# A change to a kernel

A Trainium2 kernel in raw Bass. Each change is traced through the code before it is run; then its result is given, and at the end why.

## The inputs

From the reference program:

~~~python
kernel_name = 'mk_seq_postln_d1_jaxref_r4_444ed0'
_drawn_inputs = setup_inputs
def setup_inputs(seed: int=0):
    np.random.seed(seed)
    _w = jnp.asarray
    def _L0_attn_setup():
        import jax, jax.numpy as jnp
        import numpy as np
        STAGES = 3
        CAUSAL = True
        def sine_positional_encoding(T, D, dtype=jnp.float32):
            pos = jnp.arange(T, dtype=dtype)[:, None]
            i = jnp.arange(D)[None, :]
            angle = pos / jnp.power(jnp.asarray(10000.0, dtype), (2 * (i // 2)).astype(dtype) / D)
            return jnp.where(i % 2 == 0, jnp.sin(angle), jnp.cos(angle))
        key = jax.random.key(seed)
        kX, kWp, kbp, kWf, kbf = jax.random.split(key, 5)
        B, T, D = (4, 1024, 256)
        X = jax.random.normal(kX, (B, T, D), dtype=jnp.float32)
        Wp = jax.random.normal(kWp, (D, (STAGES + 1) * D), dtype=jnp.float32) / np.sqrt(D)
        bp = jnp.zeros(((STAGES + 1) * D,), dtype=jnp.float32)
        Wf = jax.random.normal(kWf, (D, STAGES * D), dtype=jnp.float32) / np.sqrt(D)
        bf = jnp.zeros((STAGES * D,), dtype=jnp.float32)
        return {'X': X, 'Wp': Wp, 'bp': bp, 'Wf': Wf, 'bf': bf}
    _L0_attn_in = _L0_attn_setup()
    def _L0_ffn_setup():
        import jax, jax.numpy as jnp
        import numpy as np
        DIM = 256
        HIDDEN = 768
        SCALE = 1.0 / 127.0
        def _dequant(w_int, dtype):
            return w_int.astype(dtype) * jnp.asarray(SCALE, dtype)
        key = jax.random.key(seed)
        k_x, k_g, k_u, k_d = jax.random.split(key, 4)
        x = jax.random.normal(k_x, (4, 512, DIM), dtype=jnp.float32)
        w_gate = jax.random.randint(k_g, (HIDDEN, DIM), -127, 128, dtype=jnp.int32)
        w_up = jax.random.randint(k_u, (HIDDEN, DIM), -127, 128, dtype=jnp.int32)
        w_down = jax.random.randint(k_d, (DIM, HIDDEN), -127, 128, dtype=jnp.int32)
        return {'x': x, 'w_gate': w_gate, 'w_up': w_up, 'w_down': w_down}
    _L0_ffn_in = _L0_ffn_setup()
    _d = {'L0_attn_X': _L0_attn_in['X'], 'L0_attn_Wp': _L0_attn_in['Wp'], 'L0_attn_bp': _L0_attn_in['bp'], 'L0_attn_Wf': _L0_attn_in['Wf'], 'L0_attn_bf': _L0_attn_in['bf'], 'L0_ffn_w_gate': _L0_ffn_in['w_gate'], 'L0_ffn_w_up': _L0_ffn_in['w_up'], 'L0_ffn_w_down': _L0_ffn_in['w_down']}
    _x0 = _d['L0_attn_X']
    _d['L0_attn_X'] = jax.random.normal(jax.random.fold_in(jax.random.key(seed), 1), (4, 2048, 256), dtype=_x0.dtype)
    del _x0
    return _d
def setup_inputs(seed=0):
    import zlib
    import numpy as np
    out = dict(_drawn_inputs(seed))
    spreads = {'L0_attn_bp': (0.0, 0.1), 'L0_attn_bf': (0.0, 0.1)}
    factors = {}
    for name, (base, spread) in spreads.items():
        noise = np.random.default_rng([zlib.crc32(name.encode()), seed]).standard_normal(out[name].shape)
        drawn = base * np.exp(spread * noise) if base else spread * noise
        out[name] = jnp.asarray(drawn.astype(out[name].dtype))
    for name, factor in factors.items():
        out[name] = (out[name] * factor).astype(out[name].dtype)
    return out
~~~

## The kernel

This version passes the check below. Parts that the changes do not touch are left out, as marked.

~~~python
from contextlib import ExitStack
import numpy as np
import concourse.bass as bass
from concourse import mybir
F32 = mybir.dt.float32
F16 = mybir.dt.float16
I32 = mybir.dt.int32
F32R = mybir.dt.float32r
ALU = mybir.AluOpType
ACT = mybir.ActivationFunctionType
P = 128
NB, T, D = 4, 2048, 256
NS = 3
NA = T // P
NG, CG = 4, 64
W = NB * CG
NU = NS * NG
NE = NA - 1
NQ, CQ = 8, 8
QW = CQ * NB
NSUB, CS = 4, 16
TSLOT = 3
XTS = 3
XSS = 3
KT = D // P
NL = 2 * P
HID = 768
HM = HID // P
NTOK = NB * P
NSEG = 4
EPS = 1e-5
BSC = 2.0 ** -3
XS = 2.0 ** 10
HS = 2.0 ** -2
QS = 1.0 / 127.0
def program(nc, XT, X, WP, BP, WF, BFC, BFR, POSR, EF, EI, STEP, SEL, ONES, IDENT, WGT, WUT, WDT, OUT):
    fscr_ap = nc.dram_tensor("filter_rows", [NS * D, NL * 2], F16).ap()
    gate_ap = nc.dram_tensor("gates", [NS * NG, P, NA, W], F32).ap()
    y3_ap = nc.dram_tensor("attn_out", [NG, P, NA * W], F32).ap()
    with ExitStack() as ctx:
        def sb(name, shape, dt=F32, scope=ctx):
            return scope.enter_context(nc.sbuf_tensor(name, shape, dt))
        def sem(name):
            return ctx.enter_context(nc.semaphore(name))
# ... lines 45 to 48 left out
        bank = [ctx.enter_context(nc.psum_tensor(f"bank{i}", [P, 512], F32)) for i in range(8)]
# ... lines 50 to 56 left out
        ones = sb("ones", [P, P])
        pb = sb("pb", [P, 2, W], F16)
        nrm = sb("nrm", [P, NG, NSEG])
        ebits = sb("ebits", [P, 1], I32)
# ... lines 61 to 66 left out
        sq_done = sem("sq_done")
        with ExitStack() as scratch:
# ... lines 69 to 78 left out
            junk = sb("junk", [P, NA // NSEG, W], F16, scratch)
# ... lines 80 to 94 left out
            proj_used = sem("proj_used")
            with nc.Block() as block:
                @block.sync
                def _(sp):
                    sp.dma_start(wf[:], WF).then_inc(s_wf, 16)
                    sp.dma_start(posr[:], POSR).then_inc(s_wf, 16)
                    sp.dma_start(bfc[:], BFC).then_inc(s_wf, 16)
                    for a in range(XTS):
                        sp.dma_start(xt[:, a], XT[:, :, a]).then_inc(xt_in[a], 16)
                    sp.wait_ge(f_rows, 6)
                    sp.dma_start(fscr_ap.rearrange("(m p) l -> p m l", p=P),
                                 frow[:].rearrange("p m l h -> p m (l h)")).then_inc(f_stored, 16)
                    for a in range(NA):
                        if a + XTS < NA:
                            sp.wait_ge(x_lo, 2 * NB * (a + 1))
                            sp.dma_start(xt[:, a % XTS], XT[:, :, a + XTS]).then_inc(xt_in[a % XTS], 16)
                        sp.wait_ge(proj_used, NB * (a + 1))
                        sp.dma_start(gate_ap[:, :, a].rearrange("n p w -> p n w"),
                                     st[:, a % 2].rearrange("p s g w -> p (s g) w")).then_inc(g_out[a % 2], 16)
                    sp.wait_ge(f_stored, 16)
                @block.tensor
                def _(pe):
                    pe.wait_ge(s_wf, 48)
                    for m in range(6):
                        for h in range(2):
                            mm = pe.matmul(bank[m][:, 0:P], wf[:, h, m * P:(m + 1) * P], posr[:, turned(m // 2), h, :],
                                           start=(h == 0), stop=(h == 1))
                        mm.then_inc(f_done, 1)
                    pe.wait_ge(wp_lo, 1)
                    pe.wait_ge(f_tmp, 6)
                    for n in range(NA * NB):
                        if n >= 4:
                            pe.wait_ge(proj_used, n - 3)
                        for half in range(2):
                            pe.wait_ge(x_lo, 2 * n + half + 1)
                            for k in range(KT):
                                for q, (hx, hw) in enumerate(((0, 0), (0, 1), (1, 0))):
                                    mm = pe.matmul(bank[n % 4 * 2 + half][:, :], xs[:, n % XSS, half, hx, k, :],
                                                   wps[:, hw, k, half * 512:(half + 1) * 512],
                                                   start=(k == 0 and q == 0), stop=(k == KT - 1 and q == 2))
                            mm.then_inc(proj_done, 1)
                @block.scalar
                def _(act):
                    act.dma_start(wp, WP).then_inc(wp_in, 16)
                    act.dma_start(bp[:], BP.partition_broadcast(P)).then_inc(bp_in, 16)
                    for m in range(6):
                        act.wait_ge(f_tmp, m + 1)
                        act.wait_ge(f_zero, 1)
                        nc.scalar.activation(frow[:, m, taps(m), 0], ftmp[:, m * P:(m + 1) * P], ACT.Copy).then_inc(f_hi, 1)
                    act.wait_ge(wp_in, 16)
                    nc.scalar.activation(wps[:, 0], wp, ACT.Copy).then_inc(wp_hi, 1)
                    def squares(s):
                        act.wait_ge(proj_used, NB * (4 * s + 4))
                        for g in range(NG):
                            if NG * s + g:
                                act.wait_ge(sq_done, NG * s + g)
                            nc.scalar.activation(junk[:], y[:, g, 4 * s:4 * s + 4, :], ACT.Square,
                                                 accum_out=nrm[:, g, s:s + 1]).then_inc(sq_done, 1)
                    for a in range(NA):
                        for b in range(NB):
                            n = a * NB + b
                            if b == 0:
                                act.wait_ge(xt_in[a % XTS], (a // XTS + 1) * 16)
                            if n >= XSS:
                                act.wait_ge(proj_done, 2 * (n - XSS) + 2)
                            for half, src in enumerate((xt[:, a % XTS, :, b, ::-1], xt[:, a % XTS, :, b, :])):
                                nc.scalar.activation(xs[:, n % XSS, half, 0], src, ACT.Copy).then_inc(x_hi, 1)
                        if a == 1:
                            act.dma_start(ef[:], EF).then_inc(s_tab, 16)
                            act.dma_start(ei[:], EI).then_inc(s_tab, 16)
                            act.dma_start(step[:], STEP).then_inc(s_tab, 16)
                            act.dma_start(sel[:], SEL).then_inc(s_tab, 16)
                            act.dma_start(bfr[:], BFR.partition_broadcast(P // 2)).then_inc(s_tab, 16)
                            act.dma_start(ones[:], ONES).then_inc(s_ones, 16)
                        if a == 2:
                            act.wait_ge(s_wf, 48)
                            for i in range(NS):
                                sign_a = -1.0 if turned(i) else 1.0
                                for r, j, h, sign in ((0, 0, 0, sign_a), (0, 1, 1, 1.0), (1, 0, 1, -1.0), (1, 1, 0, sign_a)):
                                    nc.scalar.activation(
                                        wfx[:, i * NG:(i + 1) * NG, r, j, :],
                                        wf[:, h, i * D:(i + 1) * D].rearrange("p (u c) -> p u c", c=CG),
                                        ACT.Copy, scale=sign)
                        if a % 4 == 1 and a > 1:
                            squares(a // 4 - 1)
                    squares(NSEG - 1)
                @block.vector
                def _(dve):
                    for m in range(0, 6, 4):
                        nc.vector.memset(frow[:, m:m + 2, 0:P - 1, :], 0.0)
                        nc.vector.memset(frow[:, m:m + 2, NL - 1:NL, :], 0.0)
                    nc.vector.memset(frow[:, 2:4, P:NL, :], 0.0).then_inc(f_zero, 1)
                    dve.wait_ge(s_wf, 48)
                    for m in range(6):
                        dve.wait_ge(f_done, m + 1)
                        nc.vector.tensor_scalar(ftmp[:, m * P:(m + 1) * P], bank[m][:, 0:P],
                                                bfc[:, m:m + 1], None, ALU.add).then_inc(f_tmp, 1)
                    for m in range(6):
                        dve.wait_ge(f_hi, m + 1)
                        nc.vector.tensor_tensor(frow[:, m, taps(m), 1], ftmp[:, m * P:(m + 1) * P],
                                                frow[:, m, taps(m), 0], ALU.subtract).then_inc(f_rows, 1)
                    dve.wait_ge(wp_hi, 1)
                    nc.vector.tensor_tensor(wps[:, 1], wp, wps[:, 0].bitcast(F32), ALU.subtract).then_inc(wp_lo, 1)
                    dve.wait_ge(bp_in, 16)
                    for a in range(NA):
                        s = a % 2
                        if a >= 2:
                            dve.wait_ge(g_out[s], a // 2 * 16)
                        if a == 1:
                            dve.wait_ge(wp_lo, 1)
                        for b in range(NB):
                            n = a * NB + b
                            lo, hi = bank[n % 4 * 2], bank[n % 4 * 2 + 1]
                            dve.wait_ge(proj_done, 2 * n + 1)
                            nc.vector.tensor_tensor(
                                y[:, :, a, :].rearrange("p g (c b) -> p g c b", b=NB)[:, :, :, b],
                                lo[:, 0:D].rearrange("p (g c) -> p g c", g=NG),
                                bp[:, 0:D].rearrange("p (g c) -> p g c", g=NG), ALU.add)
                            nc.vector.tensor_tensor(
                                st[:, s, 1].rearrange("p g (c b) -> p (g c) b", b=NB)[:, :, b],
                                lo[:, D:2 * D], bp[:, D:2 * D], ALU.add)
                            dve.wait_ge(proj_done, 2 * n + 2)
                            nc.vector.tensor_tensor(
                                st[:, s, 0::2].rearrange("p s g (c b) -> p s (g c) b", b=NB)[:, :, :, b],
                                hi[:, :].rearrange("p (s d) -> p s d", s=2),
                                bp[:, 2 * D:4 * D].rearrange("p (s d) -> p s d", s=2), ALU.add).then_inc(proj_used, 1)
                @block.gpsimd
                def _(pool):
                    nc.gpsimd.memset(pb[:], 0.0)
                    for n in range(NA * NB):
                        xtn = xt[:, n // NB % XTS, :, n % NB]
                        for half, src in enumerate((xtn[:, :, ::-1], xtn)):
                            pool.wait_ge(x_hi, 2 * n + half + 1)
                            nc.gpsimd.tensor_tensor(xs[:, n % XSS, half, 1], src, xs[:, n % XSS, half, 0].bitcast(F32),
                                                    ALU.subtract).then_inc(x_lo, 1)
        yh = sb("yh", [P, 2, NA, W], F16)
        yl = sb("yl", [P, 2, NA, W], F16)
        gate = sb("gate", [P, NA, W])
        toep = sb("toep", [P, TSLOT, CS, 2 * P], F16)
        prod = sb("prod", [P, 2, 2, 2, W])
        gz = sb("gz", [P, 3, 2, W])
        pv = sb("pv", [P // 2, W])
        b_toep, b_state, b_copy, b_out, b_pre = bank[0:2], bank[2], bank[3:5], bank[5:7], bank[7]
        toep_in = [sem(f"toep_in{k}") for k in range(TSLOT)]
        gate_in = [sem(f"gate_in{k}") for k in range(4)]
        norm_done = sem("norm_done")
        ebits_ready = sem("ebits_ready")
        scale_ready = sem("scale_ready")
        yh_ready = sem("yh_ready")
        yl_ready = sem("yl_ready")
        toep_done = sem("toep_done")
        toep_out = sem("toep_out")
        pre_done = sem("pre_done")
        pv_ready = sem("pv_ready")
        pb_hi = sem("pb_hi")
# ... lines 250 to 256 left out
        gated = sem("gated")
        y3_out = [sem(f"y3_out{k}") for k in range(4)]
        def scale(u):
            return scl[:, u % 3:u % 3 + 1].bitcast(F32)
        def unscale(u):
            return iscl[:, u % 3:u % 3 + 1].bitcast(F32)
        with nc.Block() as block:
            @block.sync
            def _(sp):
                def load_filter(s):
                    u, j = s // NSUB, s % NSUB
                    i, g = u // NG, u % NG
                    src = bass.AP(tensor=fscr_ap.tensor, offset=(i * D + g * CG + j * CS) * (2 * NL),
                                  ap=[[2, P], [2 * NL, CS], [1, 2 * P]])
                    sp.dma_start(toep[:, s % TSLOT], src).then_inc(toep_in[s % TSLOT], 16)
                def load_gate(u, q):
                    sp.dma_start(gate[:, 4 * q:4 * q + 4], gate_ap[u, :, 4 * q:4 * q + 4]).then_inc(gate_in[q], 16)
                for s in range(TSLOT):
                    load_filter(s)
                sp.wait_ge(g_out[0], NA // 2 * 16)
                sp.wait_ge(g_out[1], NA // 2 * 16)
                for q in range(4):
                    load_gate(0, q)
                for u in range(-1, NU):
                    for j in range(4):
                        s = NSUB * (u + 1) + j
                        if s + TSLOT < NU * NSUB:
                            sp.wait_ge(toep_done, 2 * s + 2)
                            load_filter(s + TSLOT)
                        if 0 <= u < NU - 1:
                            if u < NU - NG:
                                sp.wait_ge(sq_done, NG * NSEG + u * NSEG + j + 1)
                            else:
                                sp.wait_ge(gated, u * NA + 4 * j + 4)
                            load_gate(u + 1, j)
                        if u >= NU - NG:
                            g = u % NG
                            sp.wait_ge(gated, u * NA + 4 * j + 4)
                            sp.dma_start(y3_ap[g].rearrange("p (a w) -> p a w", w=W)[:, 4 * j:4 * j + 4],
                                         y[:, g, 4 * j:4 * j + 4]).then_inc(y3_out[j], 16)
                for q in range(4):
                    sp.wait_ge(y3_out[q], NG * 16)
            @block.tensor
            def _(pe):
                def state(u, k):
                    n = u * NE + k
                    e0 = k if turned(u // NG) else NA - 1 - k
                    if k == 0:
                        pe.wait_ge(yl_ready, NQ * (u + 1))
                    if n >= 1:
                        pe.wait_ge(st_copied, n)
                    for q, (e, v) in enumerate(((0, yh), (0, yl), (2, yh))):
                        for h in range(2):
                            mm = pe.matmul(b_state[:, h * W:(h + 1) * W], ef[:, e0, e + h, :], v[:, u % 2, k, :],
                                           start=(k == 0 and q == 0 and h == 0),
                                           stop=(k == NE - 1 and q == 2), skip_group_check=True)
                    mm.then_inc(st_done, 1)
                def toeplitz(u, q, part):
                    m = u * NQ + q
                    s = u * NSUB + q // 2
                    if part == 0:
                        if q % 2 == 0:
                            pe.wait_ge(toep_in[s % TSLOT], (s // TSLOT + 1) * 16)
                        pe.wait_ge(yl_ready, m + 1)
                        if m >= 2:
                            pe.wait_ge(toep_out, m - 1)
                    for c in range(part * CQ // 2, (part + 1) * CQ // 2):
                        lag = toep[:, s % TSLOT, q % 2 * CQ + c, :].rearrange("p (t h) -> p h t", h=2)
                        cols = slice((q * CQ + c) * NB, (q * CQ + c + 1) * NB)
                        dst = b_toep[m % 2][:, c * 64:(c + 1) * 64]
                        pe.matmul(dst, lag[:, 0], yh[:, u % 2, :, cols], start=True, stop=False)
                        pe.matmul(dst, lag[:, 0], yl[:, u % 2, :, cols], start=False, stop=False)
                        mm = pe.matmul(dst, lag[:, 1], yh[:, u % 2, :, cols], start=False, stop=True)
                    if part == 1:
                        mm.then_inc(toep_done, 1)
                def prefix(u, p):
                    pe.wait_ge(yl_ready, u * NQ + 2 * p + 2)
                    if p == 0 and u >= 1:
                        pe.wait_ge(pv_ready, u)
                    cols = slice(p * W // 4, (p + 1) * W // 4)
                    for a in range(NE):
                        for v in (yh, yl):
                            mm = pe.matmul(b_pre[:, cols], step[:, a, :], v[:, u % 2, a, cols],
                                           start=(a == 0 and v is yh), stop=(a == NE - 1 and v is yl))
                    if p == 3:
                        mm.then_inc(pre_done, 1)
                def norm(u):
                    pe.wait_ge(sq_done, NG * NSEG if u < NG else NG * NSEG + (u - NG + 1) * NSEG)
                    for s in range(NSEG):
                        mm = pe.matmul(b_pre[:, W:W + 1], ones[:], nrm[:, u % NG, s:s + 1],
                                       start=(s == 0), stop=(s == NSEG - 1))
                    mm.then_inc(norm_done, 1)
                def readout(u, a):
                    n = u * NE + a - 1
                    e0 = NA - 1 - a if turned(u // NG) else a
                    dst = b_out[n % 2][:, 0:W]
                    if n >= 2:
                        pe.wait_ge(z_done, n - 1)
                    if a == 1:
                        pe.wait_ge(pb_ready, u + 1)
                    pe.matmul(dst, sel[:, a, :], pb[:, u % 2, :], start=True, stop=False)
                    pe.wait_ge(gz_ready, n + 1)
                    for h in range(2):
                        mm = pe.matmul(dst, ei[:, h, e0 * P:(e0 + 1) * P], gz[:, n % 3, h, :],
                                       start=False, stop=(h == 1))
                    mm.then_inc(r_done, 1)
                pe.wait_ge(s_ones, 16)
                pe.wait_ge(s_tab, 80)
                norm(0)
                pe.wait_ge(ebits_ready, 1)
                for u in range(-1, NU + 1):
                    for k in range(NA):
                        if 0 <= u < NU and k < NE:
                            state(u, k)
                        if k == 0 and 0 <= u < NU:
                            toeplitz(u, NQ - 1, 1)
                        if u + 1 < NU:
                            if k % 2:
                                toeplitz(u + 1, k // 2, 0)
                            elif k:
                                toeplitz(u + 1, k // 2 - 1, 1)
                            if k == 7:
                                if u + 2 < NU:
                                    pe.wait_ge(ebits_ready, u + 3)
                            if k % 4 == 3:
                                prefix(u + 1, k // 4)
                        if k == 5 and u + 2 < NU:
                            if u >= 0:
                                pe.wait_ge(pv_ready, u + 1)
                            norm(u + 2)
                        if k >= 2 and 0 <= u < NU:
                            readout(u, k - 1)
                        if k == 0 and u >= 1:
                            readout(u - 1, NA - 1)
            @block.scalar
            def _(act):
                def copy(u, k):
                    n = u * NE + k
                    act.wait_ge(st_done, n + 1)
                    if n >= 2:
                        act.wait_ge(mult_done, n - 1)
                    nc.scalar.copy(b_copy[n % 2][:, :], b_state[:, :]).then_inc(st_copied, 1)
                def high(u, q):
                    if q == 0:
                        act.wait_ge(scale_ready, u + 1)
                        if u >= 2:
                            act.wait_ge(st_done, (u - 1) * NE)
                    cols = slice(q * QW, (q + 1) * QW)
                    nc.scalar.activation(yh[:, u % 2, :, cols], y[:, u % NG, :, cols], ACT.Copy,
                                         scale=scale(u)).then_inc(yh_ready, 1)
                def evacuate(u, q):
                    m = u * NQ + q
                    act.wait_ge(toep_done, m + 1)
                    nc.scalar.activation(
                        y[:, u % NG, :, q * QW:(q + 1) * QW].rearrange("p a (c b) -> p c a b", b=NB),
                        b_toep[m % 2][:, :].rearrange("p (c a b) -> p c a b", c=CQ, b=NB), ACT.Copy,
                        scale=unscale(u)).then_inc(toep_out, 1)
                def square(u, s):
                    act.wait_ge(gated, u * NA + 4 * s + 4)
                    nc.scalar.activation(gate[:, 4 * s:4 * s + 4], y[:, u % NG, 4 * s:4 * s + 4], ACT.Square,
                                         accum_out=nrm[:, u % NG, s:s + 1]).then_inc(sq_done, 1)
                for u in range(-1, NU + 1):
                    for k in range(NA):
                        if 0 <= u < NU and k < NE:
                            copy(u, k)
                        if k % 2 == 0 and u + 1 < NU:
                            high(u + 1, k // 2)
                        if k % 2 and k >= 3 and u + 1 < NU:
                            evacuate(u + 1, (k - 3) // 2)
                        if k == 1 and 0 <= u < NU:
                            evacuate(u, NQ - 1)
                        if k == 0 and 0 <= u < NU:
                            act.wait_ge(pv_ready, u + 1)
                            nc.scalar.activation(pb[0:64, u % 2], pv[:], ACT.Copy).then_inc(pb_hi, 1)
                        if k in (6, 10, 14) and 0 <= u < NU - NG:
                            square(u, (k - 6) // 4)
                        if k == 2 and 0 <= u - 1 < NU - NG:
                            square(u - 1, 3)
            @block.vector
            def _(dve):
                def factors(u):
                    dve.wait_ge(norm_done, u + 1)
                    nc.vector.tensor_scalar(ebits[:], b_pre[:, W:W + 1].bitcast(I32), 24, None,
                                            ALU.logical_shift_right).then_inc(ebits_ready, 1)
                    dve.wait_ge(ebits_ready, u + 1)
                    k = u % 3
                    nc.vector.tensor_scalar(scl[:, k:k + 1], ebits[:], -float(1 << 23), float(199 << 23),
                                            ALU.mult, ALU.add)
                    nc.vector.tensor_scalar(iscl[:, k:k + 1], ebits[:], float(1 << 23), float(55 << 23),
                                            ALU.mult, ALU.add).then_inc(scale_ready, 1)
                def multiply(u, k):
                    n = u * NE + k
                    dve.wait_ge(st_copied, n + 1)
                    if n >= 2:
                        dve.wait_ge(gz_ready, n - 1)
                    nc.vector.tensor_tensor(
                        prod[:, n % 2].rearrange("p r j (c b) -> p r j c b", b=NB),
                        b_copy[n % 2][:, :].rearrange("p (r c b) -> p r c b", r=2, b=NB).unsqueeze(2).broadcast_to(
                            [P, 2, 2, CG, NB]),
                        wfx[:, u].unsqueeze(4).broadcast_to([P, 2, 2, CG, NB]), ALU.mult).then_inc(mult_done, 1)
                def gather(u, a):
                    n = u * NE + a - 1
                    if a == 1:
                        dve.wait_ge(toep_out, NQ * (u + 1))
                    dve.wait_ge(r_done, n + 1)
                    nc.vector.scalar_tensor_tensor(
                        out=y[:, u % NG, a, :], in0=b_out[n % 2][:, 0:W], scalar=unscale(u),
                        in1=y[:, u % NG, a, :], op0=ALU.mult, op1=ALU.add).then_inc(z_done, 1)
                def low(u, q):
                    dve.wait_ge(yh_ready, u * NQ + q + 1)
                    cols = slice(q * QW, (q + 1) * QW)
                    nc.vector.scalar_tensor_tensor(
                        out=yl[:, u % 2, :, cols], in0=y[:, u % NG, :, cols], scalar=scale(u),
                        in1=yh[:, u % 2, :, cols], op0=ALU.mult, op1=ALU.subtract).then_inc(yl_ready, 1)
                factors(0)
                dve.wait_ge(scale_ready, 1)
                for u in range(-1, NU + 1):
                    for k in range(NA):
                        if 0 <= u < NU and k < NE:
                            multiply(u, k)
                        if k == 1 and 0 <= u < NU:
                            dve.wait_ge(pb_hi, u + 1)
                            nc.vector.tensor_tensor(pb[32:64, u % 2], pv[32:64, :], pb[32:64, u % 2],
                                                    ALU.subtract).then_inc(pb_ready, 1)
                        if k == 0 and u >= 1:
                            gather(u - 1, NA - 1)
                        if k >= 2 and 0 <= u < NU:
                            gather(u, k - 1)
                        if k == 0 and 0 <= u < NU:
                            i, g = u // NG, u % NG
                            dve.wait_ge(pre_done, u + 1)
                            nc.vector.scalar_tensor_tensor(
                                out=pv[:].rearrange("p (c b) -> p c b", b=NB),
                                in0=b_pre[0:64, 0:W].rearrange("p (c b) -> p c b", b=NB), scalar=BSC,
                                in1=bfr[:, i * D + g * CG:i * D + (g + 1) * CG].unsqueeze(2).broadcast_to(
                                    [P // 2, CG, NB]), op0=ALU.mult, op1=ALU.mult).then_inc(pv_ready, 1)
                        if k % 2 == 0 and u + 1 < NU:
                            if k == 0:
                                dve.wait_ge(scale_ready, u + 2)
                            low(u + 1, k // 2)
                        if k == 6 and u + 2 < NU:
                            factors(u + 2)
            @block.gpsimd
            def _(pool):
                def combine(u, k):
                    n = u * NE + k
                    pool.wait_ge(mult_done, n + 1)
                    if n >= 3:
                        pool.wait_ge(r_done, n - 2)
                    nc.gpsimd.tensor_tensor(gz[:, n % 3], prod[:, n % 2, 0], prod[:, n % 2, 1],
                                            ALU.add).then_inc(gz_ready, 1)
                def apply(u, a):
                    if a == 0:
                        pool.wait_ge(toep_out, NQ * (u + 1))
                    else:
                        pool.wait_ge(z_done, u * NE + a)
                    if a % 4 == 0:
                        pool.wait_ge(gate_in[a // 4], (u + 1) * 16)
                    nc.gpsimd.tensor_tensor(y[:, u % NG, a, :], y[:, u % NG, a, :], gate[:, a, :],
                                            ALU.mult).then_inc(gated, 1)
                for u in range(NU + 1):
                    for k in range(NA):
                        if u < NU and k < NE:
                            combine(u, k)
                        if k == 0 and u >= 1:
                            apply(u - 1, NA - 1)
                        if k >= 1 and u < NU:
                            apply(u, k - 1)
    with ExitStack() as ctx:
        def sb(name, shape, dt=F32):
            return ctx.enter_context(nc.sbuf_tensor(name, shape, dt))
        def sem(name):
            return ctx.enter_context(nc.semaphore(name))
        def psum(name):
            return ctx.enter_context(nc.psum_tensor(name, [P, 512], F32))
# ... lines 532 to 589 left out
        def _(sp):
            for par in range(2):
                sp.sem_inc(out_done[par], 16)
            def load(k, par):
                sp.dma_start(ya[:, par], yview[:, bass.ds(k, 1)].rearrange("p o g w -> p (o g) w")).then_inc(ya_in[par], 16)
                sp.dma_start(xr[:, par], xview[:, bass.ds(k, 1)].rearrange("p o b d -> p (o b) d")).then_inc(xr_in[par], 16)
            load(0, 0)
            sp.wait_ge(xr_in[0], 16)
            load(1, 1)
            sp.dma_start(wi[:, 2].rearrange("p (k h) -> p k h", k=HM), WDT).then_inc(w_in[2], 16)
            for k in range(3):
                sp.wait_ge(x1_ready, k + 1)
                load(k + 2, k % 2)
            def store(k, par):
                sp.wait_ge(oo_ready, k * NB + NB + 1)
                sp.dma_start(oview[:, bass.ds(k, 1)].rearrange("p o b d -> p (o b) d"), oo[:, par]).then_inc(out_done[par], 16)
            with sp.Fori(0, NA // 2 - 3) as kk:
                for par in range(2):
                    k = kk * 2 + par
                    sp.wait_ge(x1_ready, k + 4)
                    load(k + 5, 1 - par)
                    store(k, par)
            for k in range(NA - 6, NA):
                if k + 5 < NA:
                    sp.wait_ge(x1_ready, k + 4)
                    load(k + 5, 1 - k % 2)
                store(k, k % 2)
            sp.wait_ge(out_done[0], (NA // 2 + 1) * 16)
            sp.wait_ge(out_done[1], (NA // 2 + 1) * 16)
# ... lines 619 to 628 left out
        def add_x(eng, r2):
            eng.tensor_tensor(x1[:, r2].rearrange("p b (g c) -> p b g c", g=NG),
                              ya[:, r2].rearrange("p g (c b) -> p b g c", b=NB),
                              xr[:, r2].rearrange("p b (g c) -> p b g c", g=NG), ALU.add).then_inc(x1_ready, 1)
        def count1(k):
            return 3 if first(k) else k * 2 + 2
# ... lines 635 to 637 left out
        def _(pe):
            def transposes(k, r3):
# ... lines 640 to 642 left out
                for t in range(KT):
                    for b in range(NB):
                        mm = pe.transpose(b_t[t][:, b * P:(b + 1) * P], x1n[:, r3, b, t * P:(t + 1) * P], ident[:])
                    mm.then_inc(tr_done, 1)
            def gate_up(k, r2, m):
                for wt, bk, free, done in ((wg, b_g, sg_ready, g_done), (wu, b_u, hf_ready, u_done)):
                    if m >= 2 or not first(k):
                        pe.wait_ge(free, k * HM + m - 1)
                    for t in range(KT):
                        for y in (xh, xl):
                            mm = pe.matmul(bk[m % 2][:, :], wt[:, t, m * P:(m + 1) * P], y[:, r2, t, :],
                                           start=(t == 0 and y is xh), stop=(t == KT - 1 and y is xl))
                    mm.then_inc(done, 1)
            def down(k, r2):
                pe.wait_ge(hh_ready, k * HM + HM)
                pe.wait_ge(hl_ready, k * HM + HM)
                pe.wait_ge(zz_ready, k * 2 + 1)
                for b in range(NB):
# ... lines 661 to 665 left out
                    if b % 2:
                        mm.then_inc(d_done, 1)
            def step(k, r2, r3):
                pe.wait_ge(xh_ready, k * KT + KT)
# ... lines 670 to 685 left out
        def _(act):
            def split_x(k, par):
                act.wait_ge(tr_done, k * KT + KT)
                for t in range(KT):
                    nc.scalar.activation(xh[:, par, t, :], b_t[t][:, :], ACT.Copy, scale=XS).then_inc(xh_ready, 1)
            def silu(k, m):
                act.wait_ge(g_done, k * HM + m + 1)
                if m >= 3 or not first(k):
                    act.wait_ge(hf_ready, k * HM + m - 2)
                nc.scalar.activation(sg[:, m % 3, :], b_g[m % 2][:, :], ACT.Silu, scale=QS / XS).then_inc(sg_ready, 1)
            def high(k, r2, m):
                act.wait_ge(hf_ready, k * HM + m + 1)
                nc.scalar.activation(hh[:, r2, m, :], hf[:, m % 3, :], ACT.Copy).then_inc(hh_ready, 1)
            def step(k, r2, r3):
                silu(k, 0)
                silu(k, 1)
                high(k, r2, 0)
                if ahead(k, 1):
                    split_x(k + 1, 1 - r2)
                high(k, r2, 1)
                silu(k, 2)
                for m in range(3, HM):
                    silu(k, m)
                    high(k, r2, m - 1)
                high(k, r2, HM - 1)
            act.dma_start(ident[:], IDENT).then_inc(id_in, 16)
            act.wait_ge(xr_in[0], 16)
            act.dma_start(wi[:, 0].rearrange("p (k h) -> p k h", k=KT), WGT).then_inc(w_in[0], 16)
            act.dma_start(wi[:, 1].rearrange("p (k h) -> p k h", k=KT), WUT).then_inc(w_in[1], 16)
            for q in range(3):
                if q == 1:
                    split_x(0, 0)
                act.wait_ge(w_in[q], 16)
                nc.scalar.activation(wq[:, q], wi[:, q], ACT.Copy).then_inc(w_cast, 1)
            step(0, 0, 0)
            rounds(act.Fori, step)
        @block.vector
        def _(dve):
            def row_stats(src, slot, count):
# ... lines 725 to 731 left out
                last.then_inc(mean_ready, 1)
            def normalise(dst, src, slot, count, done):
                dve.wait_ge(rstd, count)
                for b in range(NB):
                    nc.vector.tensor_scalar(dst[:, b, :], src[:, b, :], mv[:, slot, b, 0:1], rs[:, slot, b:b + 1],
                                            ALU.subtract, ALU.mult).then_inc(done, 1)
            def stats1(k, r2, count):
                dve.wait_ge(x1_ready, k + 1)
# ... lines 740 to 742 left out
            def split_x(k, r2):
                for t in range(KT):
                    dve.wait_ge(xh_ready, k * KT + t + 1)
                    nc.vector.scalar_tensor_tensor(out=xl[:, r2, t, :], in0=b_t[t][:, :], scalar=XS,
                                                   in1=xh[:, r2, t, :], op0=ALU.mult,
                                                   op1=ALU.subtract).then_inc(xl_ready, 1)
            def product(k, m):
                dve.wait_ge(u_done, k * HM + m + 1)
# ... lines 751 to 810 left out
        def _(pool):
            def add(k, r2):
                pool.wait_ge(ya_in[r2], (k - r2) * 8 + 16)
                pool.wait_ge(xr_in[r2], (k - r2) * 8 + 16)
                add_x(nc.gpsimd, r2)
            def root(slot, count):
                pool.wait_ge(mean_ready, count)
                nc.gpsimd.tensor_tensor(rs[:, slot], mv[:, slot, :, 1], epst[:], ALU.add).then_inc(var_ready, 1)
                pool.wait_ge(var_ready, count)
                nc.gpsimd.tensor_tensor(rs[:, slot], rs[:, slot], mhalf[:], ALU.pow).then_inc(rstd, 1)
            def low(k, r2, m):
                pool.wait_ge(hh_ready, k * HM + m + 1)
                nc.gpsimd.tensor_tensor(hl[:, r2, m, :], hf[:, m % 3, :], hh[:, r2, m, :],
                                        ALU.subtract).then_inc(hl_ready, 1)
            def step(k, r2, r3):
                low(k, r2, 0)
                low(k, r2, 1)
                if ahead(k, 2):
                    root(0, count1(k))
                if ahead(k, 3):
                    pool.wait_ge(x1n_ready, k * NB + 2 * NB)
                    add(k + 3, 1 - r2)
                low(k, r2, 2)
                low(k, r2, 3)
                if not first(k):
                    root(1, count2(k))
                low(k, r2, 4)
                low(k, r2, 5)
            pool.wait_ge(const_ready, 1)
            root(0, 1)
            root(0, 2)
            pool.wait_ge(x1n_ready, NB)
            add(2, 0)
            step(0, 0, 0)
            rounds(pool.Fori, step)
            root(1, 2 * NA)
# ... lines 847 to 854 left out
    high = [x.astype(np.float16) for x in (cos, sin)]
# ... lines 856 to 866 left out
def kernel(L0_attn_X, L0_attn_Wp, L0_attn_bp, L0_attn_Wf, L0_attn_bf, L0_ffn_w_gate, L0_ffn_w_up, L0_ffn_w_down):
    import concourse.bacc as bacc
    from concourse.bass_utils import run_bass_kernel_spmd
    X = np.asarray(L0_attn_X)
# ... lines 871 to 873 left out
    cols = np.concatenate([np.arange(i * D, (i + 1) * D) for i in (0, 2, 1, 3)])
# ... lines 875 to 890 left out
    for name, a in arrays.items():
        ins[f"in_{name}"] = np.ascontiguousarray(a)
        args.append(nc.dram_tensor(f"in_{name}", a.shape, mybir.dt.from_np(a.dtype), kind="ExternalInput").ap())
    args.append(nc.dram_tensor("out_x", [NB, T, D], F32, kind="ExternalOutput").ap())
# ... lines 895 to 898 left out
~~~

## The check

Each version is built for the chip and then run in the instruction-level simulator with its race detector on. The run must end, and the outputs must be finite and agree with the reference within bounds. A version can fail by a data race, a semaphore race, a deadlock, NaN or inf, wrong values, a read of memory that it has not written, or a refusal by the build. The simulator fills memory that was never written with NaN and refuses most reads of bytes that still belong to an earlier tile.

## Change 1, to the kernel above

~~~diff
--- before.py
+++ after.py
@@ -27,7 +27,7 @@
 HID = 768
 HM = HID // P
 NTOK = NB * P
-NSEG = 4
+NSEG = 8
 EPS = 1e-5
 BSC = 2.0 ** -3
 XS = 2.0 ** 10
@@ -144,11 +144,11 @@
                     act.wait_ge(wp_in, 16)
                     nc.scalar.activation(wps[:, 0], wp, ACT.Copy).then_inc(wp_hi, 1)
                     def squares(s):
-                        act.wait_ge(proj_used, NB * (4 * s + 4))
+                        act.wait_ge(proj_used, NB * (2 * s + 2))
                         for g in range(NG):
                             if NG * s + g:
                                 act.wait_ge(sq_done, NG * s + g)
-                            nc.scalar.activation(junk[:], y[:, g, 4 * s:4 * s + 4, :], ACT.Square,
+                            nc.scalar.activation(junk[:], y[:, g, 2 * s:2 * s + 2, :], ACT.Square,
                                                  accum_out=nrm[:, g, s:s + 1]).then_inc(sq_done, 1)
                     for a in range(NA):
                         for b in range(NB):
@@ -175,8 +175,8 @@
                                         wfx[:, i * NG:(i + 1) * NG, r, j, :],
                                         wf[:, h, i * D:(i + 1) * D].rearrange("p (u c) -> p u c", c=CG),
                                         ACT.Copy, scale=sign)
-                        if a % 4 == 1 and a > 1:
-                            squares(a // 4 - 1)
+                        if a % 2 == 1 and a > 1:
+                            squares(a // 2 - 1)
                     squares(NSEG - 1)
                 @block.vector
                 def _(dve):
@@ -229,17 +229,20 @@
                                                     ALU.subtract).then_inc(x_lo, 1)
         yh = sb("yh", [P, 2, NA, W], F16)
         yl = sb("yl", [P, 2, NA, W], F16)
+        total = sb("total", [P, 1])
         gate = sb("gate", [P, NA, W])
         toep = sb("toep", [P, TSLOT, CS, 2 * P], F16)
         prod = sb("prod", [P, 2, 2, 2, W])
         gz = sb("gz", [P, 3, 2, W])
         pv = sb("pv", [P // 2, W])
-        b_toep, b_state, b_copy, b_out, b_pre = bank[0:2], bank[2], bank[3:5], bank[5:7], bank[7]
+        b_toep, b_state, b_copy, b_out, b_y, b_pre = bank[0:2], bank[2], bank[3:5], bank[5], bank[6], bank[7]
         toep_in = [sem(f"toep_in{k}") for k in range(TSLOT)]
         gate_in = [sem(f"gate_in{k}") for k in range(4)]
         norm_done = sem("norm_done")
+        norm_sum = sem("norm_sum")
         ebits_ready = sem("ebits_ready")
         scale_ready = sem("scale_ready")
+        ys_ready = sem("ys_ready")
         yh_ready = sem("yh_ready")
         yl_ready = sem("yl_ready")
         toep_done = sem("toep_done")
@@ -285,7 +288,7 @@
                             load_filter(s + TSLOT)
                         if 0 <= u < NU - 1:
                             if u < NU - NG:
-                                sp.wait_ge(sq_done, NG * NSEG + u * NSEG + j + 1)
+                                sp.wait_ge(sq_done, NG * NSEG + u * NSEG + 2 * j + 2)
                             else:
                                 sp.wait_ge(gated, u * NA + 4 * j + 4)
                             load_gate(u + 1, j)
@@ -329,27 +332,25 @@
                         mm = pe.matmul(dst, lag[:, 1], yh[:, u % 2, :, cols], start=False, stop=True)
                     if part == 1:
                         mm.then_inc(toep_done, 1)
-                def prefix(u, p):
+                def prefix(u, p, chunks):
                     pe.wait_ge(yl_ready, u * NQ + 2 * p + 2)
                     if p == 0 and u >= 1:
                         pe.wait_ge(pv_ready, u)
                     cols = slice(p * W // 4, (p + 1) * W // 4)
-                    for a in range(NE):
+                    for a in chunks:
                         for v in (yh, yl):
                             mm = pe.matmul(b_pre[:, cols], step[:, a, :], v[:, u % 2, a, cols],
                                            start=(a == 0 and v is yh), stop=(a == NE - 1 and v is yl))
-                    if p == 3:
+                    if p == 3 and a == NE - 1:
                         mm.then_inc(pre_done, 1)
                 def norm(u):
                     pe.wait_ge(sq_done, NG * NSEG if u < NG else NG * NSEG + (u - NG + 1) * NSEG)
-                    for s in range(NSEG):
-                        mm = pe.matmul(b_pre[:, W:W + 1], ones[:], nrm[:, u % NG, s:s + 1],
-                                       start=(s == 0), stop=(s == NSEG - 1))
-                    mm.then_inc(norm_done, 1)
+                    pe.matmul(b_pre[:, W:W + NSEG], ones[:], nrm[:, u % NG, :],
+                              start=True, stop=True).then_inc(norm_done, 1)
                 def readout(u, a):
                     n = u * NE + a - 1
                     e0 = NA - 1 - a if turned(u // NG) else a
-                    dst = b_out[n % 2][:, 0:W]
+                    dst = b_out[:, n % 2 * W:(n % 2 + 1) * W]
                     if n >= 2:
                         pe.wait_ge(z_done, n - 1)
                     if a == 1:
@@ -363,7 +364,7 @@
                 pe.wait_ge(s_ones, 16)
                 pe.wait_ge(s_tab, 80)
                 norm(0)
-                pe.wait_ge(ebits_ready, 1)
+                pe.wait_ge(norm_sum, 1)
                 for u in range(-1, NU + 1):
                     for k in range(NA):
                         if 0 <= u < NU and k < NE:
@@ -375,12 +376,13 @@
                                 toeplitz(u + 1, k // 2, 0)
                             elif k:
                                 toeplitz(u + 1, k // 2 - 1, 1)
-                            if k == 7:
+                            if k == NA - 1:
                                 if u + 2 < NU:
-                                    pe.wait_ge(ebits_ready, u + 3)
-                            if k % 4 == 3:
-                                prefix(u + 1, k // 4)
-                        if k == 5 and u + 2 < NU:
+                                    pe.wait_ge(norm_sum, u + 3)
+                                prefix(u + 1, 3, range(NE))
+                            elif k >= 3:
+                                prefix(u + 1, (k - 3) // 4, range((k - 3) % 4 * 4, min((k - 3) % 4 * 4 + 4, NE)))
+                        if k == 2 and u + 2 < NU:
                             if u >= 0:
                                 pe.wait_ge(pv_ready, u + 1)
                             norm(u + 2)
@@ -401,7 +403,11 @@
                         act.wait_ge(scale_ready, u + 1)
                         if u >= 2:
                             act.wait_ge(st_done, (u - 1) * NE)
+                    if u * NQ + q >= 1:
+                        act.wait_ge(yl_ready, u * NQ + q)
                     cols = slice(q * QW, (q + 1) * QW)
+                    nc.scalar.activation(b_y[:, :].rearrange("p (a w) -> p a w", w=QW), y[:, u % NG, :, cols], ACT.Copy,
+                                         scale=scale(u)).then_inc(ys_ready, 1)
                     nc.scalar.activation(yh[:, u % 2, :, cols], y[:, u % NG, :, cols], ACT.Copy,
                                          scale=scale(u)).then_inc(yh_ready, 1)
                 def evacuate(u, q):
@@ -412,31 +418,37 @@
                         b_toep[m % 2][:, :].rearrange("p (c a b) -> p c a b", c=CQ, b=NB), ACT.Copy,
                         scale=unscale(u)).then_inc(toep_out, 1)
                 def square(u, s):
-                    act.wait_ge(gated, u * NA + 4 * s + 4)
-                    nc.scalar.activation(gate[:, 4 * s:4 * s + 4], y[:, u % NG, 4 * s:4 * s + 4], ACT.Square,
+                    act.wait_ge(gated, u * NA + 2 * s + 2)
+                    nc.scalar.activation(gate[:, 2 * s:2 * s + 2], y[:, u % NG, 2 * s:2 * s + 2], ACT.Square,
                                          accum_out=nrm[:, u % NG, s:s + 1]).then_inc(sq_done, 1)
+                high(0, 0)
                 for u in range(-1, NU + 1):
                     for k in range(NA):
                         if 0 <= u < NU and k < NE:
                             copy(u, k)
-                        if k % 2 == 0 and u + 1 < NU:
-                            high(u + 1, k // 2)
-                        if k % 2 and k >= 3 and u + 1 < NU:
-                            evacuate(u + 1, (k - 3) // 2)
-                        if k == 1 and 0 <= u < NU:
-                            evacuate(u, NQ - 1)
                         if k == 0 and 0 <= u < NU:
                             act.wait_ge(pv_ready, u + 1)
                             nc.scalar.activation(pb[0:64, u % 2], pv[:], ACT.Copy).then_inc(pb_hi, 1)
-                        if k in (6, 10, 14) and 0 <= u < NU - NG:
-                            square(u, (k - 6) // 4)
-                        if k == 2 and 0 <= u - 1 < NU - NG:
-                            square(u - 1, 3)
+                        if k % 2 and k < NA - 1 and u + 1 < NU:
+                            high(u + 1, (k + 1) // 2)
+                        if k == NA - 1 and u + 2 < NU:
+                            high(u + 2, 0)
+                        if k % 2 == 0 and k >= 2 and u + 1 < NU:
+                            evacuate(u + 1, k // 2 - 1)
+                        if k == 0 and 0 <= u < NU:
+                            evacuate(u, NQ - 1)
+                        if k % 2 == 0 and k >= 6 and 0 <= u < NU - NG:
+                            square(u, k // 2 - 3)
+                        if k in (0, 2, 4) and 0 <= u - 1 < NU - NG:
+                            square(u - 1, 5 + k // 2)
             @block.vector
             def _(dve):
                 def factors(u):
                     dve.wait_ge(norm_done, u + 1)
-                    nc.vector.tensor_scalar(ebits[:], b_pre[:, W:W + 1].bitcast(I32), 24, None,
+                    nc.vector.tensor_reduce(total[:], b_pre[:, W:W + NSEG], mybir.AxisListType.X,
+                                            ALU.add).then_inc(norm_sum, 1)
+                    dve.wait_ge(norm_sum, u + 1)
+                    nc.vector.tensor_scalar(ebits[:], total[:].bitcast(I32), 24, None,
                                             ALU.logical_shift_right).then_inc(ebits_ready, 1)
                     dve.wait_ge(ebits_ready, u + 1)
                     k = u % 3
@@ -460,28 +472,27 @@
                         dve.wait_ge(toep_out, NQ * (u + 1))
                     dve.wait_ge(r_done, n + 1)
                     nc.vector.scalar_tensor_tensor(
-                        out=y[:, u % NG, a, :], in0=b_out[n % 2][:, 0:W], scalar=unscale(u),
+                        out=y[:, u % NG, a, :], in0=b_out[:, n % 2 * W:(n % 2 + 1) * W], scalar=unscale(u),
                         in1=y[:, u % NG, a, :], op0=ALU.mult, op1=ALU.add).then_inc(z_done, 1)
                 def low(u, q):
                     dve.wait_ge(yh_ready, u * NQ + q + 1)
                     cols = slice(q * QW, (q + 1) * QW)
-                    nc.vector.scalar_tensor_tensor(
-                        out=yl[:, u % 2, :, cols], in0=y[:, u % NG, :, cols], scalar=scale(u),
-                        in1=yh[:, u % 2, :, cols], op0=ALU.mult, op1=ALU.subtract).then_inc(yl_ready, 1)
+                    dve.wait_ge(ys_ready, u * NQ + q + 1)
+                    nc.vector.tensor_tensor(
+                        yl[:, u % 2, :, cols], b_y[:, :].rearrange("p (a w) -> p a w", w=QW),
+                        yh[:, u % 2, :, cols], ALU.subtract).then_inc(yl_ready, 1)
                 factors(0)
                 dve.wait_ge(scale_ready, 1)
                 for u in range(-1, NU + 1):
                     for k in range(NA):
-                        if 0 <= u < NU and k < NE:
-                            multiply(u, k)
+                        if k <= 1 and u >= 1:
+                            gather(u - 1, NA - 2 + k)
+                        if k >= 3 and 0 <= u < NU:
+                            gather(u, k - 2)
                         if k == 1 and 0 <= u < NU:
                             dve.wait_ge(pb_hi, u + 1)
                             nc.vector.tensor_tensor(pb[32:64, u % 2], pv[32:64, :], pb[32:64, u % 2],
                                                     ALU.subtract).then_inc(pb_ready, 1)
-                        if k == 0 and u >= 1:
-                            gather(u - 1, NA - 1)
-                        if k >= 2 and 0 <= u < NU:
-                            gather(u, k - 1)
                         if k == 0 and 0 <= u < NU:
                             i, g = u // NG, u % NG
                             dve.wait_ge(pre_done, u + 1)
@@ -491,11 +502,11 @@
                                 in1=bfr[:, i * D + g * CG:i * D + (g + 1) * CG].unsqueeze(2).broadcast_to(
                                     [P // 2, CG, NB]), op0=ALU.mult, op1=ALU.mult).then_inc(pv_ready, 1)
                         if k % 2 == 0 and u + 1 < NU:
-                            if k == 0:
-                                dve.wait_ge(scale_ready, u + 2)
                             low(u + 1, k // 2)
-                        if k == 6 and u + 2 < NU:
+                        if k == 3 and u + 2 < NU:
                             factors(u + 2)
+                        if 0 <= u < NU and k < NE:
+                            multiply(u, k)
             @block.gpsimd
             def _(pool):
                 def combine(u, k):
~~~

### Trace

1. Hunks in order:
- `NSEG` goes from 4 to 8. `nrm` becomes [P,4,8] and `junk` [P,2,W]. `squares(s)` covers two chunks and is called at odd a>1.
- New `total` ([P,1]), `norm_sum` and `ys_ready`. `b_out` shrinks from banks 5 and 6 to bank 5, and `b_y` takes bank 6.
- The SP gate load waits for `sq_done` at `2 * j + 2`.
- `prefix` is split into `chunks`. `norm` is one matmul to `b_pre[:, W:W+8]`, moved from k=5 to k=2. The PE wait moves from k=7 (`ebits_ready`) to k=15 (`norm_sum`).
- `readout` and `gather` use halves of bank 5.
- ACT: `high` also writes `b_y`, with a new `yl_ready` wait. The order of high, evacuate and square changes.
- DVE: `factors` reduces into `total` and moves to k=3. `low` reads `b_y`. Gathers run one trip later, `multiply` goes last, and one `scale_ready` wait is removed.

2. First squares. a=3 calls `squares(0)`, which waits `proj_used` 8 (chunks 0 and 1). a=9 calls `squares(3)`, waiting 32. a=15 calls `squares(6)`, and the tail call is `squares(7)`, waiting 64. All eight columns of `nrm` are written, and `junk` has shape [P,2,256] like its source. The count ends at 32 = NG*NSEG, which `norm(0)` waits for.

3. Later squares. Unit u takes s=0..4 at k=6,8,10,12,14 and s=5,6,7 at k=0,2,4 of the next trip. `square(u,4)` at k=14 waits `gated` for chunk 9, which pool reaches at k=10. Is `norm(u+2)` at k=2 too early? It needs unit u-2, whose last square is at trip u-1, k=4. The gate load of quarter j waits for square 2j+1, the last to write into quarter j. Unit 7 finishes at u=8. These counts close.

4. `high` and `b_y`. `high(0,0)` waits `scale_ready` 1. `high(0,1)` waits `yl_ready` 1, set by `low(0,0)` at DVE k=0. `high(1,0)` at u=-1, k=15 waits `scale_ready` 2 (factors at k=3) and `yl_ready` 8 (`low(0,7)` at k=14). The view is 16x32 = 512 fp32, one full bank. ACT writes fp32 to PSUM, and DVE reads one PSUM and one SBUF tensor, both legal. `low` waits `ys_ready` and `yh_ready`, and each new `high` waits for the previous `low`. Bank 6 is therefore handed over cleanly. Before reuse of `yh`, `st_done` (u-1)*NE covers the older unit on in-order PE.

5. Evacuation. `evacuate(u+1,q)` moves to k=2q+2, and PE issues part 1 of q at the same k. At u=-1, k=2 this is `toep_done` 1. q=7 runs at k=0 of the next trip, after PE's `toeplitz(u,7,1)`. `low` no longer reads y, so evacuation is not racing that read.

6. DVE order. Does a cycle appear? At u=0: pv (pre_done 1), `low(1,0)`, `multiply(0,0)`; then pb at k=1. PE `readout(0,1)` at k=2 needs `pb_ready` 1 and `gz_ready` 1, both available. `gather(0,1)` at k=3 needs `toep_out` 8 (ACT k=0) and `r_done` 1. PE readout a=3 at k=4 waits `z_done` 1, given at k=3. At the end, `gather(u-1,14)` and `gather(u-1,15)` run at k=0 and 1, and pool's `apply(u-1,15)` follows `combine(u,0)`, fed by `multiply(u,0)` at k=0. At u=NU the two last gathers still run. No cycle.

7. The removed `scale_ready` wait: is `unscale(u)` stale in `gather`? Gather waits `toep_out`, which comes from ACT evacuations that follow `high`, which waited `scale_ready`. It is covered transitively. `total` is written and read with `norm_sum` between.

8. Prefix arithmetic. k=3..6 do p=0 with chunks 0-3, 4-7, 8-11, 12-14; k=7..10 do p=1; k=11..14 do p=2; k=15 does p=3 over all 15. `start` falls only at a=0 and `stop` at a=14. `norm` at k=2 precedes the first start, so its bit clearing does not cut an open prefix group. Sums survive.

9. Bank 7 ownership. `norm(u+2)` at PE k=2 increments `norm_done`; DVE `factors(u+2)` at k=3 runs `tensor_reduce(total[:], b_pre[:, W:W + NSEG]`. What holds PE back from `prefix(u+1,0)` at k=3? For u=-1 the waits are `yl_ready` 2 and the Toeplitz waits; `low(0,1)` sets `yl_ready` 2 before `factors(1)` is issued. `pe.wait_ge(norm_sum, u + 3)` comes only at k=15. So prefix writes to columns 0:64 of bank 7 are unordered with the DVE read of columns 256:264. The bytes are disjoint, but the bank and quadrants are the same. The Trainium skill, "PSUM — Partial Sum Buffer", states that a TensorE write and a VectorE read in one bank and quadrant collide even at disjoint columns. The old wait at k=7 stood before the next prefix.

10. Bank 5. `dst = b_out[:, n % 2 * W:(n % 2 + 1) * W]`, guarded by `pe.wait_ge(z_done, n - 1)`. For n=2, PE needs only gather n=0 (z_done=1). Gather n=1 reads columns 256:512 after `r_done` 2, while readout n=2 may write columns 0:256. Does `gz_ready` 3 order them? It follows `multiply(0,2)` at DVE k=2, while gather n=1 is at DVE k=4, so it does not. Pool's `combine(0,2)` precedes `apply(0,1)`, so that path gives no order either. For n=100 the same holds: z_done 99 leaves gather n=99 open. Formerly parity selected separate banks. Values are safe in has_written terms, because PE finishes each group before the next start.

11. Space grows by a few bytes per partition. The left-out lines do not bear on these banks.

12. Counts, numerics and liveness hold. The faults are the same-bank accesses of steps 9 and 10. The bank 7 pair is met first, in the u=-1 trip; the bank 5 pair recurs on nearly every readout. The forecast is a PSUM bank conflict reported as a data race. The remaining doubt is whether the detector counts disjoint columns of one bank as a conflict.

Verdict before the run: it fails with a data race (chance of passing: 30 in 100).

### Result

The version failed with a data race.

~~~text
PsumBankConflict: PSUM bank conflict (core 0): DVE READ(bank7) and the earlier PE WRITE(bank7) both use PSUM bank 7, partitions 0-31, and nothing orders them: the earlier instruction is PE instruction #826 and engine DVE is only synchronized with PE instructions through #806.
Prior Instruction I-2338 :  PE Matmult out=[dt.float32@bank7_set:[[512, 128], [1, 64]]] in=[dt.float16@yl_set+768:[[8192, 128], [1, 64]], dt.float16@step_set+384:[[1920, 128], [1, 128]]] start_tensor_calc=False stop_tensor_calc=False tile_size=(128, 128) tile_position=(0, 0) 
Current Instruction I-9905 : DVE TensorReduce wait:S[norm_done]>=2 out=[dt.float32@total_set:[[1, 128], [1, 1]]] in=[dt.float32@bank7_set+256:[[512, 128], [1, 8]]] op=AluOpType.add axis=AxisListType.X  update:S[norm_sum]++1
  Fil
~~~

## Trying a fix

Steps 9 and 10 hold. I-2338 is `prefix(0, 0, ...)` at `a` = 3 in bank 7; I-9905 is the reduce of `factors(1)`, awaiting `norm_done` 2. `norm_sum` must precede the first prefix, and each bank 5 readout must await the previous gather.

~~~diff
--- before.py
+++ after.py
@@ -352,6 +352,6 @@
                     e0 = NA - 1 - a if turned(u // NG) else a
                     dst = b_out[:, n % 2 * W:(n % 2 + 1) * W]
-                    if n >= 2:
-                        pe.wait_ge(z_done, n - 1)
+                    if n >= 1:
+                        pe.wait_ge(z_done, n)
                     if a == 1:
                         pe.wait_ge(pb_ready, u + 1)
@@ -377,7 +377,7 @@
                             elif k:
                                 toeplitz(u + 1, k // 2 - 1, 1)
+                            if k == 3 and u + 2 < NU:
+                                pe.wait_ge(norm_sum, u + 3)
                             if k == NA - 1:
-                                if u + 2 < NU:
-                                    pe.wait_ge(norm_sum, u + 3)
                                 prefix(u + 1, 3, range(NE))
                             elif k >= 3:
~~~

PE now waits for the `norm_sum` increment of `factors(u + 2)` before any prefix matmul, and for gather n-1 before readout n. The new risk is a cycle, but the reduce at k=3 and each awaited gather need nothing of PE beyond its earlier trips, and at trip starts `gather(u - 1, 14)` precedes the `pv` work. Bank 6 already alternates. A fault hidden behind the first remains possible, though the other handovers count out. Chance of passing: 88 in 100.

The patched version passed the check.

The pass confirms that the two waits together leave no conflict the check reports and add no deadlock; the patched version was not run on a chip. The fault is cured, as real order is added on both banks. The `z_done` wait gives up the overlap of readout n with gather n-1. Restoring two banks for `b_out` would keep it, but some other buffer must release one. Neither hunk was tested alone, so the bank 5 wait is not proven by a run.

## Why change 1 failed

The rule is shown by the message and stated by the Trainium skill's PSUM page: a TensorE write and a VectorE read in one bank and quadrant, with nothing to order them, conflict even at disjoint columns. On trn2 the page gives `PSUM_COLLISION`, status 1004, with wrong read data possible, so a run on a chip can go wrong if the two overlap. This kernel was not run on a chip.

Before the change, the k=3 prefix was issued ahead of `norm` at k=5, and `ebits_ready` stood before the k=7 prefix. Readout parity chose between banks 5 and 6.

The trace in hindsight. Step 9 decided it.

The result settles the doubt left in step 12: the checker counts disjoint columns of one bank as a conflict.

Step 10's bank 5 fault is supported by the printed lines, but no run reported it. It holds even earlier than the case given: in the failing version, readout n=1 at PE k=3 has no `z_done` wait, while gather n=0 stands at DVE k=3 on the other half. The patched version keeps both halves in bank 5 and closes this case too, since its wait starts at n=1.

No deciding step rested on left-out lines.

To carry over. When a PSUM reader or its matmul moves in a schedule, or two buffers are packed into one bank, check that something, such as a wait or a chain of waits with queue order, orders every other engine's access to that bank and quadrant, including writes to other columns issued after the semaphore the reader waits on.
